# A change to a kernel

A Trainium2 kernel in Tile for eight cores. Each change is traced through the code before it is run; then its result is given, and at the end why.

## The inputs

From the reference program:

~~~python
kernel_name = 'mk_hybrid_d1_jaxref_r8_ca2995'
~~~

The reference program's inputs, by name, type and shape, before any split over the cores:

~~~text
L0_attn_a_x: bfloat16 [4, 1024, 128]
L0_attn_a_Wq: bfloat16 [128, 128]
L0_attn_a_Wk: bfloat16 [128, 128]
L0_attn_a_Wv: bfloat16 [128, 128]
L0_attn_a_Wo: bfloat16 [128, 128]
L0_attn_b_Wq: bfloat16 [128, 128]
L0_attn_b_bq: bfloat16 [128]
L0_attn_b_Wk: bfloat16 [128, 128]
L0_attn_b_bk: bfloat16 [128]
L0_attn_b_Wv: bfloat16 [128, 128]
L0_attn_b_bv: bfloat16 [128]
L0_attn_b_Wa: bfloat16 [16, 128]
L0_attn_b_ba: bfloat16 [16]
L0_attn_b_Wb: bfloat16 [16, 128]
L0_attn_b_bb: bfloat16 [16]
L0_attn_b_conv_q: bfloat16 [128, 1, 4]
L0_attn_b_conv_k: bfloat16 [128, 1, 4]
L0_attn_b_conv_v: bfloat16 [128, 1, 4]
L0_attn_b_Wo: bfloat16 [128, 128]
L0_attn_b_bo: bfloat16 [128]
L0_ffn_gate_w: bfloat16 [128, 8]
L0_ffn_w1: bfloat16 [8, 128, 256]
L0_ffn_w2: bfloat16 [8, 256, 128]
L0_ffn_w3: bfloat16 [8, 128, 256]
~~~

## The kernel

This version passes the check below. Parts that the changes do not touch are left out, as marked.

~~~python
import contextlib
import numpy as np
import ml_dtypes
import concourse.bass as bass
import concourse.tile as tile
from concourse import mybir
BF = mybir.dt.bfloat16
F32 = mybir.dt.float32
FP = mybir.dt.float16
ACT = mybir.ActivationFunctionType
OP = mybir.AluOpType
AX = mybir.AxisListType
def input_shard_spec():
    return {"L0_attn_a_x": (("core_a", "core_b"), None, None)}
def _pack(d, dt):
    offs, cols, o = {}, [], 0
    for k, v in d.items():
        offs[k] = (o, v.shape[1])
        cols.append(v)
        o += v.shape[1]
    return np.concatenate(cols, 1).astype(dt), offs
def _constants():
    bf = {"ident": np.eye(128)}
    cb = np.zeros((128, 512))
    for h in range(16):
        g, j = divmod(h, 4)
        cb[h * 8:h * 8 + 8, g * 128 + j * 32:g * 128 + j * 32 + 8] = np.eye(8) - 0.125
    bf["cb"] = cb
    bmq = np.zeros((128, 128))
    bmk = np.zeros((128, 128))
    selc = np.zeros((128, 4))
    for j in range(4):
        bmq[32 * j:32 * j + 8, 32 * j + 8:32 * j + 10] = 1.0
        bmk[32 * j:32 * j + 8, 32 * j + 8] = 1.0
        selc[32 * j + 8, j] = 1.0
    bf["bmq"] = bmq
    bf["bmk"] = bmk
    bf["selc"] = selc
    bf["bo"] = np.kron(np.eye(16), np.ones((8, 8)))
    bf["j8z"] = np.concatenate([np.tile(np.eye(8), (16, 1)), np.zeros((128, 8))], 1)
# ... lines 41 to 46 left out
    f = {"ident": np.eye(128), "j8": np.tile(np.eye(8), (16, 1)),
         "mhalf": np.full((128, 8), -0.5), "half": np.full((128, 8), 0.5), "ee": np.full((128, 8), np.e)}
    km = np.zeros((128, 128))
    qv = np.zeros((128, 1))
    kv = np.zeros((128, 1))
    for j in range(4):
        km[32 * j + 8, 32 * j + 9] = -1.0
        km[32 * j + 8, 32 * j + 10] = -3.5
        qv[32 * j + 10] = 1.0
        kv[32 * j + 9] = -3.5
        kv[32 * j + 10] = 88.0
    f.update(km=km, qvec=qv, kvec=kv)
    core = np.zeros((8, 128, 32), np.float32)
    for r in range(8):
        core[r, :, r ^ 1] = float(r & 1)
        core[r, :, 8 + (r ^ 1)] = float(1 - (r & 1))
    return _pack(bf, ml_dtypes.bfloat16) + _pack(f, np.float32) + (core.reshape(1024, 32), se.astype(ml_dtypes.bfloat16))
def kernel(tc, ins, outs):
    nc = tc.nc
    V, S, G, T = nc.vector, nc.scalar, nc.gpsimd, nc.tensor
# ... lines 67 to 71 left out
    EPS = 1e-5
# ... lines 73 to 75 left out
    cp = es.enter_context(tc.tile_pool(name="const", bufs=1))
    wp = es.enter_context(tc.tile_pool(name="work", bufs=1))
    sp = es.enter_context(tc.tile_pool(name="small", bufs=4))
    x = [wp.tile([128, 4, 128], BF, name="x%d" % i) for i in range(2)]
# ... lines 80 to 82 left out
    cst = cp.tile([128, blob.shape[1]], BF, name="cst")
    wa = [cp.tile([128, 128], BF, name="wa%d" % i) for i in range(4)]
    S.dma_start(out=wa[0][:], in_=ins["L0_attn_a_Wq"][:, :])
    S.dma_start(out=cst[:], in_=cb_d[:, :])
    S.dma_start(out=wa[1][:], in_=ins["L0_attn_a_Wk"][:, :])
    cstf = cp.tile([128, fblob.shape[1]], F32, name="cstf")
    S.dma_start(out=cstf[:], in_=fb_d[:, :])
    S.dma_start(out=wa[2][:], in_=ins["L0_attn_a_Wv"][:, :])
    S.dma_start(out=wa[3][:], in_=ins["L0_attn_a_Wo"][:, :])
    def C(k):
        o, n = offs[k]
        return cst[:, o:o + n]
    def CF(k):
        o, n = foffs[k]
        return cstf[:, o:o + n]
    vv = wp.tile([128, 8, 16, 32], FP, name="vv")
    G.memset(vv[:], 1.0)
    Q = nc.sync
    gw = cp.tile([128, 8], BF, name="gw")
    Q.dma_start(out=gw[:], in_=ins["L0_ffn_gate_w"][:, :])
    w1 = cp.tile([128, 8, 256], BF, name="w1")
    w3 = cp.tile([128, 8, 256], BF, name="w3")
    w2 = cp.tile([128, 8, 2, 128], BF, name="w2")
# ... lines 106 to 108 left out
    sele = cp.tile([8, 1024], BF, name="sele")
    Q.dma_start(out=sele[:], in_=se_d[:, :])
    ctab = cp.tile([128, 32], F32, name="ctab")
    Q.dma_start(out=ctab[:], in_=core_d[bass.ds(pid * 128, 128), :])
    wb = cp.tile([128, 4, 128], BF, name="wb")
    for i, k in enumerate(("Wq", "Wk", "Wv", "Wo")):
        Q.dma_start(out=wb[:, i, :], in_=ins["L0_attn_b_" + k][:, :])
    wab = cp.tile([16, 2, 128], BF, name="wab")
    Q.dma_start(out=wab[:, 0, :], in_=ins["L0_attn_b_Wa"][:, :])
    Q.dma_start(out=wab[:, 1, :], in_=ins["L0_attn_b_Wb"][:, :])
    bias_bf = cp.tile([128, 16], BF, name="bias_bf")
# ... lines 120 to 123 left out
    gbias = cp.tile([16, 2], BF, name="gbias")
    Q.dma_start(out=gbias[:, 0:1], in_=ins["L0_attn_b_ba"][:].unsqueeze(1))
    Q.dma_start(out=gbias[:, 1:2], in_=ins["L0_attn_b_bb"][:].unsqueeze(1))
    borow = cp.tile([1, 128], BF, name="borow")
    Q.dma_start(out=borow[:], in_=ins["L0_attn_b_bo"][:].unsqueeze(0))
    ident = C("ident")
    idt = cp.tile([128, 128], FP, name="idt")
    identh = idt[:]
    nident = cp.tile([128, 128], BF, name="nident")
    ones = cp.tile([128, 128], BF, name="ones")
    G.memset(ones[:], 1.0)
    def layernorm(srcs, dsts, tag, mid=None):
        n = len(srcs)
        mv = sp.tile([128, n, 2], F32, name="mv", tag="mv" + tag, bufs=1)
        for k in range(n):
            st = sp.tile([128, 6], F32, name="bst", tag="bst")
            V.bn_stats(out=st[:], in_=srcs[k])
            V.bn_aggr(out=mv[:, k, :], in_=st[:])
        rs = sp.tile([128, n], F32, name="rs", tag="rs" + tag, bufs=1)
        V.tensor_scalar(out=rs[:], in0=mv[:, :, 1], scalar1=EPS, scalar2=None, op0=OP.add)
        G.tensor_tensor(out=rs[:], in0=rs[:], in1=CF("mhalf")[:, 0:n], op=OP.pow)
        if mid:
            mid()
        for k in range(n):
            V.tensor_scalar(out=dsts[k], in0=srcs[k], scalar1=mv[:, k, 0:1], scalar2=rs[:, k:k + 1],
                            op0=OP.subtract, op1=OP.mult)
    x1 = wp.tile([128, 4, 128], F32, name="x1")
    x2 = wp.tile([128, 4, 128], F32, name="x2")
    wbT = cp.tile([128, 3, 128], BF, name="wbT")
    woT = cp.tile([128, 128], BF, name="woT")
    gateT = cp.tile([128, 2, 128], BF, name="gateT")
    bias = cp.tile([128, 16], F32, name="bias")
    gb = cp.tile([128, 2], F32, name="gb")
    dconv = cp.tile([128, 12, 128], BF, name="dconv")
    be8 = cp.tile([128, 8, 128], BF, name="be8")
    xn = [wp.tile([128, 4, 128], FP, name="xn%d" % i) for i in range(2)]
    xnT = [wp.tile([128, 512], FP, name="xnT%d" % i) for i in range(2)]
    wqT = wp.tile([128, 512], FP, name="wqT")
    wkT = wp.tile([128, 512], FP, name="wkT")
    wvT = wp.tile([128, 128], BF, name="wvT")
    qT = [wp.tile([128, 512], FP, name="qT%d" % g) for g in range(4)]
    kT = [wp.tile([128, 1024], FP, name="kT%d" % g) for g in range(4)]
    wopad = wp.tile([128, 4, 4, 32], BF, name="wopad")
    wopT = wp.tile([128, 4, 128], BF, name="wopT")
    G.memset(wopad[:], 0.0)
    G.tensor_copy(out=wopad[:, :, :, 16:24], in_=wa[3][:].rearrange("p (g j d) -> p g j d", g=4, j=4))
    G.tensor_copy(out=wopad[:, :, :, 0:8], in_=wa[3][:].rearrange("p (g j d) -> p g j d", g=4, j=4))
    oT = wp.tile([128, 4, 512], FP, name="oT")
    recs = wp.tile([128, 4, 16], F32, name="recs")
    with tc.tile_pool(name="attA", bufs=1) as ap, tc.psum_pool(name="psA", bufs=1) as pp, \
            tc.manual_schedule(engines={mybir.EngineType.PE, mybir.EngineType.Activation, mybir.EngineType.DVE}):
        def misc(shape, dt=F32, name="ms"):
            return pp.tile(shape, dt, name=name, tag="ms", bufs=1)
        def pkt():
            return pp.tile([128, 2, 512], F32, name="pk", tag="pk", bufs=1)
        def trans(i, eng):
            pt = pp.tile([128, 4, 128], FP, name="ptr", tag="sc", bufs=2)
            for k in range(4):
                T.transpose(pt[:, k, :], xn[i][:, k, :], identh)
            if eng is S:
                S.copy(out=xnT[i][:], in_=pt[:])
            else:
                V.tensor_copy(out=xnT[i][:], in_=pt[:])
        layernorm([x[0][:, k, :] for k in range(4)], [xn[0][:, k, :] for k in range(4)], "a0", mid=lambda: V.tensor_copy(out=idt[:], in_=ident))
        ps = misc([128, 512])
        T.matmul(ps[:], lhsT=wa[0][:], rhs=C("cb"), start=True, stop=True)
        S.copy(out=wqT[:], in_=ps[:])
        pk = pkt()
        T.matmul(pk[:, 0, :], lhsT=wa[1][:], rhs=C("cb"), start=True, stop=True)
        S.copy(out=wkT[:], in_=pk[:, 0, :])
        T.matmul(pk[:, 1, 0:128], lhsT=wa[2][:], rhs=ident, start=True, stop=True)
        S.copy(out=wvT[:], in_=pk[:, 1, 0:128])
        trans(0, S)
        layernorm([x[1][:, k, :] for k in range(4)], [xn[1][:, k, :] for k in range(4)], "a1")
        trans(1, V)
        def kbias(g, km):
            pv = misc([128, 1])
            T.matmul(pv[:], lhsT=CF("km"), rhs=km, start=True, stop=True)
            kb = ap.tile([128, 1], F32, name="kb", tag="kb", bufs=2)
            V.tensor_tensor(out=kb[:], in0=pv[:], in1=CF("kvec"), op=OP.add)
            return kb
        def project0():
            r7 = float(1.0 / np.sqrt(7.0))
            sq = ap.tile([128, 3, 512], FP, name="sq", tag="sq", bufs=2)
            km = ap.tile([128, 3], F32, name="km0")
            pk = pkt()
            ps = misc([128, 512])
            for i in range(2):
                T.matmul(pk[:, i, :], lhsT=wkT[:, 0:128], rhs=xnT[i][:], start=True, stop=True)
                S.activation(out=sq[:, 1 + i, :], in_=pk[:, i, :], func=ACT.Square, scale=r7)
            T.matmul(ps[:], lhsT=wqT[:, 0:128], rhs=xnT[0][:], start=True, stop=True)
            S.activation(out=sq[:, 0, :], in_=ps[:], func=ACT.Square, scale=r7)
            for i in range(2):
                T.matmul(pk[:, i, :], lhsT=C("bmk"), rhs=sq[:, 1 + i, :], start=False, stop=True, skip_group_check=True)
                V.tensor_reduce(out=km[:, i:i + 1], in_=pk[:, i, :], op=OP.max, axis=AX.X)
            V.tensor_tensor(out=km[:, 2:3], in0=km[:, 0:1], in1=km[:, 1:2], op=OP.max)
            T.matmul(ps[:], lhsT=C("bmq"), rhs=sq[:, 0, :], start=False, stop=True, skip_group_check=True)
            S.activation(out=qT[0][:], in_=ps[:], func=ACT.Identity, bias=CF("qvec"))
            kb = kbias(0, km[:, 2:3])
            V.tensor_scalar(out=kT[0][:, 0:256], in0=pk[:, 0, 0:256], scalar1=kb[:], scalar2=None, op0=OP.add)
            V.tensor_scalar(out=kT[0][:, 256:512], in0=pk[:, 0, 256:512], scalar1=kb[:], scalar2=None, op0=OP.add)
            return lambda: V.tensor_scalar(out=kT[0][:, 512:1024], in0=pk[:, 1, :], scalar1=kb[:], scalar2=None, op0=OP.add)
        def project(g):
            ps = misc([128, 512])
            T.matmul(ps[:], lhsT=wqT[:, g * 128:(g + 1) * 128], rhs=xnT[0][:], start=True, stop=True)
            pk = pkt()
            for i in range(2):
                T.matmul(pk[:, i, :], lhsT=wkT[:, g * 128:(g + 1) * 128], rhs=xnT[i][:], start=True, stop=True)
            sq = ap.tile([128, 3, 512], FP, name="sq", tag="sq", bufs=2)
            s7 = ap.tile([128, 3, 512], FP, name="s7", tag="s7", bufs=2)
            V.tensor_scalar(out=s7[:, 0, :], in0=ps[:], scalar1=float(1.0 / 7.0), scalar2=None, op0=OP.mult)
            V.tensor_tensor(out=sq[:, 0, :], in0=ps[:], in1=s7[:, 0, :], op=OP.mult)
            yield
            V.tensor_scalar(out=s7[:, 1:3, :], in0=pk[:], scalar1=float(1.0 / 7.0), scalar2=None, op0=OP.mult)
            V.tensor_tensor(out=sq[:, 1:3, :], in0=pk[:], in1=s7[:, 1:3, :], op=OP.mult)
            yield
            T.matmul(ps[:], lhsT=C("bmq"), rhs=sq[:, 0, :], start=False, stop=True, skip_group_check=True)
            V.tensor_scalar(out=qT[g][:], in0=ps[:], scalar1=CF("qvec"), scalar2=None, op0=OP.add)
            yield
            yield
            for i in range(2):
                T.matmul(pk[:, i, :], lhsT=C("bmk"), rhs=sq[:, 1 + i, :], start=False, stop=True, skip_group_check=True)
            km = ap.tile([128, 1], F32, name="km", tag="km", bufs=2)
            V.tensor_reduce(out=km[:], in_=pk[:].rearrange("p a b -> p (a b)"), op=OP.max, axis=AX.X)
            yield
            yield
            kb = kbias(g, km[:])
            V.tensor_scalar(out=kT[g][:], in0=pk[:].rearrange("p a b -> p (a b)"), scalar1=kb[:], scalar2=None, op0=OP.add)
        def values(i):
            ps = misc([128, 512])
            for kt in range(4):
                T.matmul(ps[:, kt * 128:(kt + 1) * 128], lhsT=xnT[i][:, kt * 128:(kt + 1) * 128], rhs=wvT[:], start=True, stop=True)
            pv = ps[:].rearrange("p (t h d) -> p t h d", t=4, d=8)
            V.tensor_copy(out=vv[:, 4 * i:4 * i + 4, :, 0:8], in_=pv)
            V.tensor_tensor(out=vv[:, 4 * i:4 * i + 4, :, 16:24], in0=pv, in1=vv[:, 4 * i:4 * i + 4, :, 0:8], op=OP.subtract)
            yield
        def prep_wo():
            ps = misc([128, 4, 128])
            for g in range(4):
                T.matmul(ps[:, g, :], lhsT=wopad[:, g, :, :], rhs=ident, start=True, stop=True)
            V.tensor_copy(out=wopT[:], in_=ps[:])
            yield
        def prep_b():
            ps = misc([128, 4, 128])
            for i in range(4):
                T.matmul(ps[:, i, :], lhsT=wb[:, i, :], rhs=ident, start=True, stop=True)
            V.tensor_copy(out=wbT[:], in_=ps[:, 0:3, :])
            V.tensor_copy(out=woT[:], in_=ps[:, 3, :])
            yield
            ps = misc([128, 512])
            for i in range(2):
                T.matmul(ps[:, i * 128:(i + 1) * 128], lhsT=wab[:, i, :], rhs=C("rep")[0:16, :], start=True, stop=True)
            T.matmul(ps[:, 256:258], lhsT=C("rep")[0:16, :], rhs=gbias[:], start=True, stop=True)
            V.tensor_copy(out=gateT[:], in_=ps[:, 0:256].rearrange("p (a b) -> p a b", a=2))
            V.tensor_copy(out=gb[:], in_=ps[:, 256:258])
            V.tensor_scalar(out=nident[:], in0=ident, scalar1=-1.0, scalar2=None, op0=OP.mult)
            yield
        CH = 2
        units = [(g, kt, j) for g in range(4) for kt in range(8) for j in range(4)]
        av = {}
        done = []
        def finish_group(g):
            asb = ap.tile([128, 512], FP, name="asb", tag="asb", bufs=2)
            V.tensor_scalar(out=asb[:], in0=av[g][:], scalar1=float(2.0 ** -10), scalar2=None, op0=OP.mult)
            yield
            pd = misc([128, 4, 4])
            for k in range(4):
                T.matmul(pd[:, k, :], lhsT=asb[:, k * 128:(k + 1) * 128], rhs=C("selc"), start=True, stop=True)
            V.reciprocal(out=recs[:, g, :], in_=pd[:].rearrange("p a b -> p (a b)"))
            rh = ap.tile([128, 16, 2], BF, name="rh", tag="rh", bufs=2)
            V.tensor_copy(out=rh[:, :, 0], in_=recs[:, g, :])
            V.tensor_tensor(out=rh[:, :, 1], in0=recs[:, g, :], in1=rh[:, :, 0], op=OP.subtract)
            rx = ap.tile([128, 2, 16, 32], BF, name="rx", tag="rx", bufs=2)
            for i in range(2):
                V.tensor_copy(out=rx[:, i], in_=rh[:, :, i].unsqueeze(2).to_broadcast([128, 16, 32]))
            yield
            yield
            pr = misc([128, 4, 128])
            for k in range(4):
                for i in range(2):
                    T.matmul(pr[:, k, :], lhsT=rx[:, i, 4 * k:4 * k + 4, :].rearrange("p a b -> p (a b)"), rhs=ident,
                             start=(i == 0), stop=(i == 1))
            V.tensor_tensor(out=oT[:, g, :], in0=asb[:], in1=pr[:].rearrange("p a b -> p (a b)"), op=OP.mult)
            yield
        def flush(items):
            for (g, kt, j, pt, idx) in items:
                if (kt, j) == (0, 0):
                    av[g] = pp.tile([128, 512], F32, name="av", tag="av", bufs=1)
                T.matmul(av[g][32 * j:32 * j + 32, :], lhsT=vv[:, kt, 4 * g + j, :], rhs=pt[:, idx, :],
                         start=(kt == 0), stop=(kt == 7), tile_position=(0, 32 * j))
                if (kt, j) == (7, 3):
                    done.append(g)
        late = project0()
        bg = []
        def step():
            while bg:
                try:
                    next(bg[0])
                    return
                except StopIteration:
                    bg.pop(0)
        def late_k():
            late()
            yield
        bg += [late_k(), values(0), values(1), project(1), prep_wo(), project(2), prep_b(), project(3)]
        pending = []
        for ci, c0 in enumerate(range(0, len(units), CH)):
            us = units[c0:c0 + CH]
            ps = pp.tile([128, CH, 512], F32, name="sc", tag="sc", bufs=2)
            for idx, (g, kt, j) in enumerate(us):
                T.matmul(ps[:, idx, :], lhsT=kT[g][32 * j:32 * j + 32, kt * 128:(kt + 1) * 128],
                         rhs=qT[g][32 * j:32 * j + 32, :], start=True, stop=True, tile_position=(32 * j, 0))
            pt = ap.tile([128, CH, 512], FP, name="pt", tag="pt", bufs=7)
            S.activation(out=pt[:, 0:len(us), :], in_=ps[:, 0:len(us), :], func=ACT.Exp, scale=0.125)
            pending += [(g, kt, j, pt, idx) for idx, (g, kt, j) in enumerate(us)]
            if ci % 2 == 1 and len(pending) >= 8:
                flush(pending[:4])
                pending = pending[4:]
            if done:
                bg.insert(1 if bg and ci % 16 not in (1, 3) else 0, finish_group(done.pop(0)))
            step()
        while pending:
            flush(pending[:4])
            pending = pending[4:]
        while bg:
            step()
        for _ in finish_group(3):
            pass
        po = misc([128, 4, 128])
        for k in range(4):
            for g in range(4):
                T.matmul(po[:, k, :], lhsT=oT[:, g, k * 128:(k + 1) * 128], rhs=wopT[:, g, :], start=(g == 0), stop=(g == 3))
        V.tensor_tensor(out=x1[:], in0=po[:], in1=x[0][:], op=OP.add)
    G.tensor_copy(out=bias[:, 0:3], in_=bias_bf[:, 0:3])
    G.tensor_copy(out=bias[:, 4:16], in_=bias_bf[:, 4:16])
    for i in range(12):
        G.tensor_scalar(out=dconv[:, i, :], in0=ident, scalar1=bias[:, 4 + i:5 + i], scalar2=1.0, op0=OP.mult, op1=OP.mult)
    for e in range(8):
        G.tensor_scalar(out=be8[:, e, :], in0=C("bo"), scalar1=CF("j8")[:, e:e + 1], scalar2=1.0, op0=OP.mult, op1=OP.mult)
    gwf = cp.tile([128, 8], F32, name="gwf")
    G.tensor_copy(out=gwf[:], in_=gw[:])
    m2 = [cp.tile([128, 4, 8], F32, name="m2_%d" % i) for i in range(2)]
    for m in m2:
        G.memset(m[:], -3.0e38)
    def ffn(xi, write, tag, m2):
        with tc.tile_pool(name="ffn" + tag, bufs=1) as ap, tc.psum_pool(name="psF" + tag, bufs=1) as pp:
            def misc(shape, dt=F32):
                return pp.tile(shape, dt, name="ms", tag="ms", bufs=1)
            xf = ap.tile([128, 4, 128], F32, name="xf")
            layernorm([xi[:, k, :] for k in range(4)], [xf[:, k, :] for k in range(4)], "f" + tag)
            xfT = ap.tile([128, 512], F32, name="xfT")
            xbT = ap.tile([128, 512], FP, name="xbT")
            xr = ap.tile([128, 2, 8, 256], FP, name="xr")
            pt = misc([128, 4, 128])
            for k in range(4):
                T.transpose(pt[:, k, :], xf[:, k, :], CF("ident"))
            V.tensor_copy(out=xfT[:], in_=pt[:])
            S.copy(out=xbT[:], in_=pt[:])
            pl = misc([128, 4, 8])
            for k in range(4):
                T.matmul(pl[:, k, :], lhsT=xfT[:, k * 128:(k + 1) * 128], rhs=gwf[:], start=True, stop=True)
            lg = ap.tile([128, 4, 8], F32, name="lg")
# ... lines 386 to 388 left out
            def up(n):
                hf, e = units[n]
                pa = pp.tile([128, 2, 256], F32, name="pa", tag="pa", bufs=2)
                for f in range(2):
                    T.matmul(pa[:, f, :], lhsT=w1[:, e, f * 128:(f + 1) * 128], rhs=xbT[:, hf * 256:(hf + 1) * 256], start=True, stop=True)
                sa = ap.tile([128, 2, 256], BF, name="sa", tag="sa", bufs=6)
                S.activation(out=sa[:], in_=pa[:], func=ACT.Silu)
                sas[n] = sa
            for n in range(4):
                up(n)
            m8 = ap.tile([128, 4, 8], F32, name="m8")
            rp = ap.tile([128, 4, 8], F32, name="rp")
            for k in range(4):
                V.max(out=m8[:, k, :], in_=lg[:, k, :])
            d = ap.tile([128, 4], F32, name="d")
            V.tensor_tensor(out=d[:], in0=m8[:, :, 1], in1=m8[:, :, 0], op=OP.subtract)
            ww = ap.tile([128, 4], F32, name="ww")
            G.tensor_tensor(out=ww[:], in0=CF("ee")[:, 0:4], in1=d[:], op=OP.pow)
            V.tensor_copy(out=m2[:, :, 0:2], in_=m8[:, :, 0:2])
            for k in range(4):
                V.match_replace(out=rp[:, k, :], in_to_replace=m2[:, k, :], in_values=lg[:, k, :], imm_value=-1.0e30)
            is1 = ap.tile([128, 4, 8], F32, name="is1")
            V.tensor_tensor(out=is1[:], in0=lg[:], in1=m8[:, :, 0:1].to_broadcast([128, 4, 8]), op=OP.is_equal)
            sl = ap.tile([128, 4, 8], F32, name="sl")
            V.tensor_scalar(out=sl[:], in0=rp[:], scalar1=-1.0e29, scalar2=None, op0=OP.is_lt)
            gg = ap.tile([128, 3, 4], F32, name="gg")
            V.tensor_scalar(out=gg[:, 2, :], in0=ww[:], scalar1=1.0, scalar2=None, op0=OP.add)
            V.reciprocal(out=gg[:, 0, :], in_=gg[:, 2, :])
            V.tensor_tensor(out=gg[:, 1, :], in0=gg[:, 0, :], in1=ww[:], op=OP.mult)
            V.tensor_tensor(out=gg[:, 2, :], in0=gg[:, 0, :], in1=gg[:, 1, :], op=OP.subtract)
            V.tensor_tensor(out=is1[:], in0=is1[:], in1=gg[:, 2, :].unsqueeze(2).to_broadcast([128, 4, 8]), op=OP.mult)
            V.tensor_tensor(out=is1[:], in0=is1[:], in1=gg[:, 1, :].unsqueeze(2).to_broadcast([128, 4, 8]), op=OP.add)
            rt = ap.tile([128, 4, 8], FP, name="rt")
            V.tensor_tensor(out=rt[:], in0=is1[:], in1=sl[:], op=OP.mult)
# ... lines 423 to 425 left out
            rtT = ap.tile([8, 512], FP, name="rtT")
            V.tensor_copy(out=rtT[:], in_=prt[:])
            def route(n):
                hf, e = units[n]
                pb = pp.tile([128, 2, 256], F32, name="pb", tag="pb", bufs=4)
                for i in range(2):
                    T.matmul(pb[:, i, :], lhsT=sele[:, (e + i) * 128:(e + i + 1) * 128], rhs=rtT[:, hf * 256:(hf + 1) * 256], start=True, stop=True)
                xs = xbT[:, hf * 256:(hf + 1) * 256].unsqueeze(1).to_broadcast([128, 2, 256])
                if n % 4 == 0:
                    V.tensor_tensor(out=xr[:, hf, e:e + 2, :], in0=xs, in1=pb[:], op=OP.mult)
                else:
                    rb = ap.tile([128, 2, 256], FP, name="rb", tag="rb", bufs=2)
                    S.copy(out=rb[:], in_=pb[:])
                    V.tensor_tensor(out=xr[:, hf, e:e + 2, :], in0=xs, in1=rb[:], op=OP.mult)
            route(0)
            route(2)
            py = pp.tile([128, 4, 128], F32, name="py", tag="py")
            hs = {}
            def down(n):
                hf, e = units[n]
                h = hs.pop(n)
                for k in range(2):
                    for f in range(2):
                        T.matmul(py[:, 2 * hf + k, :], lhsT=h[:, f, k * 128:(k + 1) * 128], rhs=w2[:, e, f, :],
                                 start=(e == 0 and f == 0 and k == 0 and hf == 0), stop=(e == 7 and f == 1), skip_group_check=True)
                if e == 7:
                    write(hf, py[:, 2 * hf:2 * hf + 2, :])
            for n, (hf, e) in enumerate(units):
                pb = pp.tile([128, 2, 256], F32, name="pb", tag="pb", bufs=4)
                for f in range(2):
                    T.matmul(pb[:, f, :], lhsT=w3[:, e, f * 128:(f + 1) * 128], rhs=xr[:, hf, e, :], start=True, stop=True)
                h = ap.tile([128, 2, 256], BF, name="h", tag="h", bufs=3)
                V.tensor_tensor(out=h[:], in0=sas.pop(n)[:], in1=pb[:], op=OP.mult)
                hs[n] = h
                if n + 4 < 16:
# ... lines 461 to 466 left out
    def w1out(hf, py):
        V.tensor_tensor(out=x2[:, 2 * hf:2 * hf + 2, :], in0=py, in1=x1[:, 2 * hf:2 * hf + 2, :], op=OP.add)
    ffn(x1, w1out, "1", m2[0])
    x3 = wp.tile([128, 4, 128], F32, name="x3")
    CC, NT, SG, J = 8, 64, 8, 8
    with tc.tile_pool(name="attB", bufs=1) as ap, tc.psum_pool(name="psB", bufs=1) as pp:
        def pj(shape=[128, 512], dt=F32):
            return pp.tile(shape, dt, name="pj", tag="pj", bufs=3)
        def pc(shape, dt=F32):
            return pp.tile(shape, dt, name="pc", tag="pc", bufs=2)
        def tcv(t):
            return t.rearrange("p (t c) -> p t c", t=CC)
        xb = ap.tile([128, 4, 128], FP, name="xb")
        layernorm([x2[:, k, :] for k in range(4)], [xb[:, k, :] for k in range(4)], "b")
        xbT = ap.tile([128, 512], FP, name="xbTb")
        edge = ap.tile([128, 4], FP, name="edge")
        halo = ap.tile([128, 8, 4], FP, name="halo")
        u = [ap.tile([128, 515], BF, name="u%d" % i) for i in range(3)]
        qkr = [ap.tile([128, CC, NT], F32, name="qkr%d" % i) for i in range(2)]
        qkv = [ap.tile([128, CC, NT], FP if i < 2 else BF, name="qkv%d" % i) for i in range(3)]
        aT = ap.tile([128, CC, NT], F32, name="aT")
        bT = ap.tile([128, CC, NT], F32, name="bT")
        hx = ap.tile([128, 4], FP, name="hx")
# ... lines 490 to 492 left out
        V.tensor_copy(out=edge[:, 0:2], in_=pt[:, 3, 126:128])
        V.tensor_copy(out=edge[:, 2:4], in_=pt[:, 0, 0:2])
# ... lines 495 to 498 left out
        V.tensor_copy(out=xbT[:], in_=pt[:])
        for i in (1, 0, 2):
            ps = pj()
            T.matmul(ps[:], lhsT=wbT[:, i, :], rhs=xbT[:], start=True, stop=True)
            S.activation(out=u[i][:, 2:514], in_=ps[:], func=ACT.Silu, bias=bias[:, i:i + 1])
        flags = ap.tile([128, 2], F32, name="flags")
        V.tensor_reduce(out=flags[:], in_=ctab[:, 0:16].rearrange("p (a b) -> p a b", a=2), op=OP.add, axis=AX.X)
        hp = ap.tile([128, 4, 8], F32, name="hp")
        for i in range(2):
            V.tensor_tensor(out=hp[:, 2 * i:2 * i + 2, :], in0=halo[:, :, 2 * i:2 * i + 2].rearrange("p r f -> p f r"),
                            in1=ctab[:, 8 * i:8 * i + 8].unsqueeze(1).to_broadcast([128, 2, 8]), op=OP.mult)
        hs = ap.tile([128, 4], F32, name="hs")
        V.tensor_reduce(out=hs[:], in_=hp[:], op=OP.add, axis=AX.X)
        V.tensor_copy(out=hx[:], in_=hs[:])
        ph = pc([128, 3, 4])
        hu = ap.tile([128, 3, 4], F32, name="hu")
        for i in (1, 0, 2):
            T.matmul(ph[:, i, :], lhsT=wbT[:, i, :], rhs=hx[:], start=True, stop=True)
            S.activation(out=hu[:, i, :], in_=ph[:, i, :], func=ACT.Silu, bias=bias[:, i:i + 1])
            V.tensor_scalar(out=u[i][:, 0:2], in0=hu[:, i, 0:2], scalar1=flags[:, 0:1], scalar2=None, op0=OP.mult)
            V.tensor_scalar(out=u[i][:, 514:515], in0=hu[:, i, 2:3], scalar1=flags[:, 1:2], scalar2=None, op0=OP.mult)
        for i in (1, 0, 2):
            ps = pj()
            for t in range(4):
                T.matmul(ps[:], lhsT=dconv[:, 4 * i + t, :], rhs=u[i][:, t:t + 512], start=(t == 0), stop=(t == 3))
            S.activation(out=(qkr[i] if i < 2 else qkv[i])[:].rearrange("p t c -> p c t"), in_=ps[:].rearrange("p (c t) -> p c t", t=CC), func=ACT.Silu)
        for i, dst in ((0, aT), (1, bT)):
            ps = pj()
            T.matmul(ps[:], lhsT=gateT[:, i, :], rhs=xbT[:], start=True, stop=True)
            S.activation(out=dst[:].rearrange("p t c -> p c t"), in_=ps[:].rearrange("p (c t) -> p c t", t=CC),
                         func=ACT.Sigmoid, bias=gb[:, i:i + 1])
        nrm = ap.tile([128, 2, 4], F32, name="nrm")
        pn = pc([128, 2, 4])
        for i in (1, 0):
            sq = ap.tile([128, 512], BF, name="sqb", tag="sqb", bufs=2)
            r = qkr[i][:].rearrange("p t c -> p (t c)")
            V.tensor_tensor(out=sq[:], in0=r, in1=r, op=OP.mult)
            for k in range(4):
                T.matmul(pn[:, i, k:k + 1], lhsT=sq[:, k * 128:(k + 1) * 128], rhs=ones[:, 0:1], start=True, stop=True)
        V.tensor_copy(out=nrm[:], in_=pn[:])
        n8 = nrm[:].rearrange("p a b -> p (a b)")
        G.tensor_tensor(out=n8, in0=n8, in1=CF("half"), op=OP.pow)
        V.tensor_scalar(out=n8, in0=n8, scalar1=1e-6, scalar2=None, op0=OP.add)
        V.reciprocal(out=n8, in_=n8)
        for i in (1, 0):
            ps = pj([128, 4, 128])
            for k in range(4):
                T.matmul(ps[:, k, :], lhsT=nrm[:, i, k:k + 1].to_broadcast([128, 128]), rhs=CF("ident"), start=True, stop=True)
            V.tensor_tensor(out=qkv[i][:].rearrange("p t c -> p (t c)"), in0=qkr[i][:].rearrange("p t c -> p (t c)"),
                            in1=ps[:].rearrange("p a b -> p (a b)"), op=OP.mult)
# ... lines 549 to 552 left out
        dec = ap.tile([128, CC * 576], F32, name="dec")
        def decv(o):
            return dec[:, (CC - 1 - o) * 512:(CC - 1 - o) * 512 + (CC - o) * NT]
        G.tensor_copy(out=decv(0), in_=b2)
        for o in range(1, CC):
            G.tensor_tensor(out=decv(o), in0=a2[:, o * NT:], in1=decv(o - 1)[:, 0:(CC - o) * NT], op=OP.mult)
        gam = ap.tile([128, 512], F32, name="gam")
        V.tensor_copy(out=gam[:, 0:NT], in_=a2[:, 0:NT])
        for t in range(1, CC):
            V.tensor_tensor(out=gam[:, t * NT:(t + 1) * NT], in0=gam[:, (t - 1) * NT:t * NT], in1=a2[:, t * NT:(t + 1) * NT], op=OP.mult)
        A = ap.tile([128, CC, 512], FP, name="A")
        X = [ap.tile([128, CC, NT], F32, name="X%d" % i) for i in range(2)]
        DKK = ap.tile([128, CC, 512], FP, name="DKK")
        QB = ap.tile([128, 8, 512], FP, name="QB")
        for o in range(1, CC):
            n = (CC - o) * NT
            pr = ap.tile([128, 512], FP, name="pr", tag="pr", bufs=4)
# ... lines 570 to 573 left out
        for d in range(8):
            ps = pj()
            T.matmul(ps[:], lhsT=be8[:, d, :], rhs=q, start=True, stop=True)
            S.copy(out=QB[:, d, :], in_=ps[:])
        V.tensor_tensor(out=X[1][:], in0=tcv(gam[:]), in1=qkv[1][:], op=OP.mult)
        S.copy(out=X[0][:], in_=qkv[2][:])
        DK = ap.tile([128, CC, NT], FP, name="DK")
        V.tensor_tensor(out=DK[:], in0=dec[:].rearrange("p (t x) -> p t x", x=576)[:, :, 0:NT], in1=qkv[1][:], op=OP.mult)
# ... lines 582 to 584 left out
        t1 = ap.tile([128, NT, 8], F32, name="t1")
        G.tensor_tensor(out=t1[:], in0=CF("j8").unsqueeze(1).to_broadcast([128, NT, 8]),
                        in1=gam[:, 7 * NT:].unsqueeze(2).to_broadcast([128, NT, 8]), op=OP.mult)
        def subst(w):
            for i in range(CC - 1):
                n = CC - 1 - i
                tmp = ap.tile([128, CC - 1, NT], F32, name="tmp", tag="tmp", bufs=2)
                V.tensor_tensor(out=tmp[:, 0:n], in0=A[:, 1:CC - i, i * NT:(i + 1) * NT],
                                in1=X[w][:, i:i + 1].to_broadcast([128, n, NT]), op=OP.mult)
                V.tensor_tensor(out=X[w][:, i + 1:], in0=X[w][:, i + 1:], in1=tmp[:, 0:n], op=OP.subtract)
        W = ap.tile([128, CC, NT], FP, name="W")
        TV = ap.tile([128, CC, NT], BF, name="TV")
        MM = ap.tile([128, J, SG, 8], BF, name="MM")
        NN = ap.tile([128, J, SG, 16], BF, name="NN")
        G.memset(NN[:], 0.0)
        def outer(lhs, other, dt, write):
            acc = pp.tile([128, NT, 8], F32, name="pacc", tag="pacc", bufs=2)
            pms = []
            for e in range(8):
                ps = pj()
                T.matmul(ps[:], lhsT=be8[:, e, :], rhs=lhs, start=True, stop=True)
                if e % 2 == 0:
                    pm = ap.tile([128, 2, CC, NT], dt, name="pm", tag="pm", bufs=3)
                    pms.append(pm)
                if e in (1, 4, 6):
                    V.tensor_tensor(out=pm[:, e % 2], in0=tcv(ps[:]), in1=other, op=OP.mult)
                else:
                    eb = ap.tile([128, 512], dt, name="eb", tag="eb", bufs=3)
                    S.copy(out=eb[:], in_=ps[:])
                    V.tensor_tensor(out=pm[:, e % 2], in0=tcv(eb[:]), in1=other, op=OP.mult)
                if e % 2 == 1:
                    for t in range(CC):
                        T.matmul(acc[:, :, e - 1:e + 1].rearrange("p c e -> p e c"), lhsT=ident, rhs=pm[:, :, t, :], start=(e == 1 and t == 0), stop=(t == 7), skip_group_check=True)
            write(acc)
        subst(1)
        V.tensor_copy(out=W[:], in_=X[1][:])
# ... lines 621 to 624 left out
        V.tensor_copy(out=TV[:], in_=X[0][:])
        EM = [ap.tile([128, SG, 128], BF, name="EM%d" % j) for j in range(J)]
        def expand(dst, src):
            V.tensor_tensor(out=dst.rearrange("p s (h e) -> p s h e", e=8), in0=src.unsqueeze(2).to_broadcast([128, SG, 16, 8]),
                            in1=C("bo").rearrange("p (h e) -> p h e", e=8).unsqueeze(1).to_broadcast([128, SG, 16, 8]), op=OP.mult)
        outer(TV[:].rearrange("p t c -> p (t c)"), DK[:], BF,
              lambda acc: V.tensor_copy(out=NN[:, :, :, 8:16].rearrange("p j s e -> p s j e"), in_=acc[:].rearrange("p (s j) e -> p s j e", s=SG)))
        PS = ap.tile([128, 2, SG, 16], BF, name="PS")
# ... lines 633 to 643 left out
        EPt = ap.tile([128, SG, 128], BF, name="EPt")
        EP = ap.tile([128, SG, 128], BF, name="EP")
        expand(EPt[:], Pend[:, :, 0:8])
        Ssg = ap.tile([128, SG + 1, 8], BF, name="Ssg")
# ... lines 648 to 656 left out
        po = pp.tile([128, 512], F32, name="po", tag="po", bufs=1)
        TV2 = TV[:].rearrange("p t c -> p (t c)")
        W2 = W[:].rearrange("p t c -> p (t c)")
        def offset_out(o, a, b, idm, start, stop):
            n = (CC - o) * NT
            pr = ap.tile([128, 512], BF, name="pr2", tag="pr", bufs=4)
            V.tensor_tensor(out=pr[:, 0:n], in0=a[:, o * NT:], in1=b[:, 0:n], op=OP.mult)
            ps = pj()
            T.matmul(ps[:, 0:n], lhsT=C("bo"), rhs=pr[:, 0:n], start=True, stop=True)
            ob = ap.tile([128, 512], BF, name="ob", tag="ob", bufs=3)
            V.tensor_tensor(out=ob[:, 0:n], in0=ps[:, 0:n], in1=DKK[:, o, 0:n], op=OP.mult)
            T.matmul(po[:, o * NT:], lhsT=idm, rhs=ob[:, 0:n], start=start, stop=stop, skip_group_check=True)
        def seg_chain(n, work):
            for s in range(n):
                ps = pc([128, 8])
                T.matmul(ps[:], lhsT=ident, rhs=Pend[:, s, 8:16], start=True, stop=False, skip_group_check=True)
                T.matmul(ps[:], lhsT=EP[:, s, :], rhs=Ssg[:, s, :], start=False, stop=True, skip_group_check=True)
                S.copy(out=Ssg[:, s + 1, :], in_=ps[:])
                if work and s in work:
                    work[s]()
        lw = {s: (lambda o=s: offset_out(o, q, TV2, ident, o == 0, False)) for s in range(4)}
        seg_chain(SG, lw)
        rec = ap.tile([128, 8, 8], BF, name="rec")
# ... lines 680 to 685 left out
        rpx = ap.tile([128, 8, 8], F32, name="rpx")
        V.tensor_tensor(out=rpx[:], in0=rec[:].rearrange("p r f -> p f r"), in1=ctab[:, 0:8].unsqueeze(1).to_broadcast([128, 8, 8]), op=OP.mult)
        s0 = ap.tile([128, 8], F32, name="s0")
        V.tensor_reduce(out=s0[:], in_=rpx[:], op=OP.add, axis=AX.X)
        V.tensor_copy(out=Ssg[:, 0, :], in_=s0[:])
        seg_chain(SG - 1, {0: lambda: offset_out(6, q, TV2, ident, False, False), 1: lambda: offset_out(7, q, TV2, ident, False, False)})
        St = [ap.tile([128, SG, 8], BF, name="St%d" % j) for j in range(J)]
        Sall = ap.tile([128, 8, J, SG], BF, name="Sall")
        z = ap.tile([128, CC, NT], BF, name="z")
        zp = ap.tile([128, 8, CC, NT], BF, name="zp")
# ... lines 696 to 705 left out
        pz = pp.tile([128, 512], F32, name="pz", tag="pacc", bufs=2)
# ... lines 707 to 710 left out
        S.copy(out=z[:].rearrange("p t c -> p (t c)"), in_=pz[:])
        zg = ap.tile([128, 512], BF, name="zg")
        z2 = z[:].rearrange("p t c -> p (t c)")
        V.tensor_tensor(out=zg[:], in0=pz[:], in1=gam[:], op=OP.mult)
# ... lines 715 to 717 left out
        OT = ap.tile([128, 512], BF, name="OT")
        V.tensor_copy(out=OT[:].rearrange("p (c t) -> p t c", t=CC), in_=tcv(po[:]))
        pf = pp.tile([128, 4, 128], F32, name="pf", tag="pacc", bufs=2)
# ... lines 721 to 723 left out
        V.tensor_tensor(out=x3[:], in0=pf[:], in1=x2[:], op=OP.add)
    mine = wp.tile([128, 4, 128], BF, name="mine")
    every = [wp.tile([128, 8, 256], BF, name="every%d" % i) for i in range(2)]
    of = outs[0][:, :, :].rearrange("b s e -> (b s) e").rearrange("(r k p) e -> p r k e", p=128, k=4)
    def w2out(hf, py):
        m = mine[:, 2 * hf:2 * hf + 2, :]
        V.tensor_tensor(out=m, in0=py, in1=x3[:, 2 * hf:2 * hf + 2, :], op=OP.add)
        with tc.collective(replica_groups=[list(range(8))], shared_outs=[every[hf][:]], sems=1) as cc:
            (rv,) = cc.sems
            cc.remote_dma_broadcast_einops(every[hf][:], m.rearrange("p a b -> p (a b)"), remote_sem=rv, repeat="R p f -> S p R f")
            cc.wait_inc(rv, 16, acquire=[every[hf][:]])
        ev = every[hf][:].rearrange("p r (k e) -> p r k e", k=2)
        nc.sync.dma_start(out=of[:, :, 2 * hf, :], in_=ev[:, :, 0, :])
        (S if hf else nc.sync).dma_start(out=of[:, :, 2 * hf + 1, :], in_=ev[:, :, 1, :])
# ... lines 738 to 740 left out
~~~

## The check

Each version is built for the chip and then run in the instruction-level simulator with its race detector on. The run must end, and the outputs must be finite and agree with the reference within bounds. A version can fail by a data race, a semaphore race, a deadlock, NaN or inf, wrong values, a read of memory that it has not written, or a refusal by the build. The simulator fills memory that was never written with NaN and refuses most reads of bytes that still belong to an earlier tile. Tile gives a tile its slot at its first write; tiles of one tag take their slots in the order in which the code first writes them, while other ready work may be reordered; a deadlock over slots is found when the kernel is built. The race detector takes semaphore waits and drains, with what follows from them, as order. Queue order serves between TensorE's matmuls and transposes, except in the row-tile case below; on another engine it does not order a compute instruction's write after an earlier compute instruction's read, whatever the distance. It also counts as data races, when nothing orders them, two engines on one PSUM bank and 32-partition quadrant, reads included; two matmuls from different row tiles of one tiling mode into one bank and quadrant; and two Pool instructions in which different Q7 cores both read or both write the same 16 partitions, the cores being counted from each operand's start partition. A wait on an engine's compute instruction covers its earlier compute instructions. Most reads of SBUF or PSUM bytes last written under another tensor's name are refused, padding included.

## Change 1, to the kernel above

~~~diff
--- before.py
+++ after.py
@@ -132,6 +132,22 @@
     nident = cp.tile([128, 128], BF, name="nident")
     ones = cp.tile([128, 128], BF, name="ones")
     G.memset(ones[:], 1.0)
+    def ln_stats(srcs, tag):
+        n = len(srcs)
+        mv = sp.tile([128, n, 2], F32, name="mv", tag="mv" + tag, bufs=1)
+        st = sp.tile([128, n, 6], F32, name="bst", tag="bst" + tag, bufs=1)
+        for k in range(n):
+            V.bn_stats(out=st[:, k, :], in_=srcs[k])
+        for k in range(n):
+            V.bn_aggr(out=mv[:, k, :], in_=st[:, k, :])
+        rs = sp.tile([128, n], F32, name="rs", tag="rs" + tag, bufs=1)
+        V.tensor_scalar(out=rs[:], in0=mv[:, :, 1], scalar1=EPS, scalar2=None, op0=OP.add)
+        G.tensor_tensor(out=rs[:], in0=rs[:], in1=CF("mhalf")[:, 0:n], op=OP.pow)
+        return mv, rs
+    def ln_apply(mv, rs, srcs, dsts):
+        for k in range(len(srcs)):
+            V.tensor_scalar(out=dsts[k], in0=srcs[k], scalar1=mv[:, k, 0:1], scalar2=rs[:, k:k + 1],
+                            op0=OP.subtract, op1=OP.mult)
     def layernorm(srcs, dsts, tag, mid=None):
         n = len(srcs)
         mv = sp.tile([128, n, 2], F32, name="mv", tag="mv" + tag, bufs=1)
@@ -165,13 +181,10 @@
     kT = [wp.tile([128, 1024], FP, name="kT%d" % g) for g in range(4)]
     wopad = wp.tile([128, 4, 4, 32], BF, name="wopad")
     wopT = wp.tile([128, 4, 128], BF, name="wopT")
-    G.memset(wopad[:], 0.0)
-    G.tensor_copy(out=wopad[:, :, :, 16:24], in_=wa[3][:].rearrange("p (g j d) -> p g j d", g=4, j=4))
-    G.tensor_copy(out=wopad[:, :, :, 0:8], in_=wa[3][:].rearrange("p (g j d) -> p g j d", g=4, j=4))
     oT = wp.tile([128, 4, 512], FP, name="oT")
     recs = wp.tile([128, 4, 16], F32, name="recs")
     with tc.tile_pool(name="attA", bufs=1) as ap, tc.psum_pool(name="psA", bufs=1) as pp, \
-            tc.manual_schedule(engines={mybir.EngineType.PE, mybir.EngineType.Activation, mybir.EngineType.DVE}):
+            tc.manual_schedule(engines={mybir.EngineType.PE, mybir.EngineType.Activation, mybir.EngineType.DVE, mybir.EngineType.Pool}):
         def misc(shape, dt=F32, name="ms"):
             return pp.tile(shape, dt, name=name, tag="ms", bufs=1)
         def pkt():
@@ -184,18 +197,26 @@
                 S.copy(out=xnT[i][:], in_=pt[:])
             else:
                 V.tensor_copy(out=xnT[i][:], in_=pt[:])
-        layernorm([x[0][:, k, :] for k in range(4)], [xn[0][:, k, :] for k in range(4)], "a0", mid=lambda: V.tensor_copy(out=idt[:], in_=ident))
+        lnf = []
+        for i in range(2):
+            xs = [x[i][:, k, :] for k in range(4)]
+            lnf.append(ln_stats(xs, "a%d" % i) + (xs, [xn[i][:, k, :] for k in range(4)]))
+            if i == 0:
+                V.tensor_copy(out=idt[:], in_=ident)
+        ln_apply(*lnf[0])
         ps = misc([128, 512])
-        T.matmul(ps[:], lhsT=wa[0][:], rhs=C("cb"), start=True, stop=True)
-        S.copy(out=wqT[:], in_=ps[:])
+        T.matmul(ps[:], lhsT=wa[1][:], rhs=C("cb"), start=True, stop=True)
+        S.copy(out=wkT[:], in_=ps[:])
         pk = pkt()
-        T.matmul(pk[:, 0, :], lhsT=wa[1][:], rhs=C("cb"), start=True, stop=True)
-        S.copy(out=wkT[:], in_=pk[:, 0, :])
+        T.matmul(pk[:, 0, :], lhsT=wa[0][:], rhs=C("cb"), start=True, stop=True)
+        S.copy(out=wqT[:], in_=pk[:, 0, :])
         T.matmul(pk[:, 1, 0:128], lhsT=wa[2][:], rhs=ident, start=True, stop=True)
         S.copy(out=wvT[:], in_=pk[:, 1, 0:128])
         trans(0, S)
-        layernorm([x[1][:, k, :] for k in range(4)], [xn[1][:, k, :] for k in range(4)], "a1")
-        trans(1, V)
+        ln_apply(*lnf[1])
+        G.memset(wopad[:], 0.0)
+        G.tensor_copy(out=wopad[:, :, :, 16:24], in_=wa[3][:].rearrange("p (g j d) -> p g j d", g=4, j=4))
+        G.tensor_copy(out=wopad[:, :, :, 0:8], in_=wa[3][:].rearrange("p (g j d) -> p g j d", g=4, j=4))
         def kbias(g, km):
             pv = misc([128, 1])
             T.matmul(pv[:], lhsT=CF("km"), rhs=km, start=True, stop=True)
@@ -208,17 +229,20 @@
             km = ap.tile([128, 3], F32, name="km0")
             pk = pkt()
             ps = misc([128, 512])
-            for i in range(2):
-                T.matmul(pk[:, i, :], lhsT=wkT[:, 0:128], rhs=xnT[i][:], start=True, stop=True)
-                S.activation(out=sq[:, 1 + i, :], in_=pk[:, i, :], func=ACT.Square, scale=r7)
+            T.matmul(pk[:, 0, :], lhsT=wkT[:, 0:128], rhs=xnT[0][:], start=True, stop=True)
+            S.activation(out=sq[:, 1, :], in_=pk[:, 0, :], func=ACT.Square, scale=r7)
             T.matmul(ps[:], lhsT=wqT[:, 0:128], rhs=xnT[0][:], start=True, stop=True)
             S.activation(out=sq[:, 0, :], in_=ps[:], func=ACT.Square, scale=r7)
-            for i in range(2):
-                T.matmul(pk[:, i, :], lhsT=C("bmk"), rhs=sq[:, 1 + i, :], start=False, stop=True, skip_group_check=True)
-                V.tensor_reduce(out=km[:, i:i + 1], in_=pk[:, i, :], op=OP.max, axis=AX.X)
-            V.tensor_tensor(out=km[:, 2:3], in0=km[:, 0:1], in1=km[:, 1:2], op=OP.max)
+            trans(1, V)
+            T.matmul(pk[:, 1, :], lhsT=wkT[:, 0:128], rhs=xnT[1][:], start=True, stop=True)
+            S.activation(out=sq[:, 2, :], in_=pk[:, 1, :], func=ACT.Square, scale=r7)
+            T.matmul(pk[:, 0, :], lhsT=C("bmk"), rhs=sq[:, 1, :], start=False, stop=True, skip_group_check=True)
+            V.tensor_reduce(out=km[:, 0:1], in_=pk[:, 0, :], op=OP.max, axis=AX.X)
             T.matmul(ps[:], lhsT=C("bmq"), rhs=sq[:, 0, :], start=False, stop=True, skip_group_check=True)
             S.activation(out=qT[0][:], in_=ps[:], func=ACT.Identity, bias=CF("qvec"))
+            T.matmul(pk[:, 1, :], lhsT=C("bmk"), rhs=sq[:, 2, :], start=False, stop=True, skip_group_check=True)
+            V.tensor_reduce(out=km[:, 1:2], in_=pk[:, 1, :], op=OP.max, axis=AX.X)
+            V.tensor_tensor(out=km[:, 2:3], in0=km[:, 0:1], in1=km[:, 1:2], op=OP.max)
             kb = kbias(0, km[:, 2:3])
             V.tensor_scalar(out=kT[0][:, 0:256], in0=pk[:, 0, 0:256], scalar1=kb[:], scalar2=None, op0=OP.add)
             V.tensor_scalar(out=kT[0][:, 256:512], in0=pk[:, 0, 256:512], scalar1=kb[:], scalar2=None, op0=OP.add)
@@ -234,6 +258,7 @@
             V.tensor_scalar(out=s7[:, 0, :], in0=ps[:], scalar1=float(1.0 / 7.0), scalar2=None, op0=OP.mult)
             V.tensor_tensor(out=sq[:, 0, :], in0=ps[:], in1=s7[:, 0, :], op=OP.mult)
             yield
+            yield
             V.tensor_scalar(out=s7[:, 1:3, :], in0=pk[:], scalar1=float(1.0 / 7.0), scalar2=None, op0=OP.mult)
             V.tensor_tensor(out=sq[:, 1:3, :], in0=pk[:], in1=s7[:, 1:3, :], op=OP.mult)
             yield
@@ -249,6 +274,8 @@
             yield
             kb = kbias(g, km[:])
             V.tensor_scalar(out=kT[g][:], in0=pk[:].rearrange("p a b -> p (a b)"), scalar1=kb[:], scalar2=None, op0=OP.add)
+            projected.add(g)
+            yield
         def values(i):
             ps = misc([128, 512])
             for kt in range(4):
@@ -257,11 +284,13 @@
             V.tensor_copy(out=vv[:, 4 * i:4 * i + 4, :, 0:8], in_=pv)
             V.tensor_tensor(out=vv[:, 4 * i:4 * i + 4, :, 16:24], in0=pv, in1=vv[:, 4 * i:4 * i + 4, :, 0:8], op=OP.subtract)
             yield
+            yield
         def prep_wo():
             ps = misc([128, 4, 128])
             for g in range(4):
                 T.matmul(ps[:, g, :], lhsT=wopad[:, g, :, :], rhs=ident, start=True, stop=True)
             V.tensor_copy(out=wopT[:], in_=ps[:])
+            yield
             yield
         def prep_b():
             ps = misc([128, 4, 128])
@@ -269,6 +298,7 @@
                 T.matmul(ps[:, i, :], lhsT=wb[:, i, :], rhs=ident, start=True, stop=True)
             V.tensor_copy(out=wbT[:], in_=ps[:, 0:3, :])
             V.tensor_copy(out=woT[:], in_=ps[:, 3, :])
+            yield
             yield
             ps = misc([128, 512])
             for i in range(2):
@@ -282,10 +312,9 @@
         units = [(g, kt, j) for g in range(4) for kt in range(8) for j in range(4)]
         av = {}
         done = []
+        asbs = {}
         def finish_group(g):
-            asb = ap.tile([128, 512], FP, name="asb", tag="asb", bufs=2)
-            V.tensor_scalar(out=asb[:], in0=av[g][:], scalar1=float(2.0 ** -10), scalar2=None, op0=OP.mult)
-            yield
+            asb = asbs[g]
             pd = misc([128, 4, 4])
             for k in range(4):
                 T.matmul(pd[:, k, :], lhsT=asb[:, k * 128:(k + 1) * 128], rhs=C("selc"), start=True, stop=True)
@@ -313,22 +342,32 @@
                          start=(kt == 0), stop=(kt == 7), tile_position=(0, 32 * j))
                 if (kt, j) == (7, 3):
                     done.append(g)
+                    asbs[g] = ap.tile([128, 512], FP, name="asb", tag="asb", bufs=2)
+                    V.tensor_scalar(out=asbs[g][:], in0=av[g][:], scalar1=float(2.0 ** -10), scalar2=None, op0=OP.mult)
         late = project0()
         bg = []
+        started = []
         def step():
             while bg:
                 try:
                     next(bg[0])
+                    started[:] = [1]
                     return
                 except StopIteration:
                     bg.pop(0)
+                    started.clear()
         def late_k():
             late()
             yield
-        bg += [late_k(), values(0), values(1), project(1), prep_wo(), project(2), prep_b(), project(3)]
+        plan = {0: [late_k(), values(0), values(1), project(1)], 1: [project(2), prep_wo()], 2: [project(3)], 3: [prep_b()]}
+        projected = {0}
         pending = []
         for ci, c0 in enumerate(range(0, len(units), CH)):
             us = units[c0:c0 + CH]
+            if ci % 16 == 0:
+                bg += plan[ci // 16]
+            while us[0][0] not in projected:
+                step()
             ps = pp.tile([128, CH, 512], F32, name="sc", tag="sc", bufs=2)
             for idx, (g, kt, j) in enumerate(us):
                 T.matmul(ps[:, idx, :], lhsT=kT[g][32 * j:32 * j + 32, kt * 128:(kt + 1) * 128],
@@ -339,9 +378,9 @@
             if ci % 2 == 1 and len(pending) >= 8:
                 flush(pending[:4])
                 pending = pending[4:]
+            step()
             if done:
-                bg.insert(1 if bg and ci % 16 not in (1, 3) else 0, finish_group(done.pop(0)))
-            step()
+                bg.insert(1 if started else 0, finish_group(done.pop(0)))
         while pending:
             flush(pending[:4])
             pending = pending[4:]
~~~

### Trace

1. Hunks in order.
 - `ln_stats`/`ln_apply`: new helpers, with tags `mva0/1`, `bsta0/1`, `rsa0/1`, each bufs=1.
 - `wopad` memset and copies: moved inside the attention scope. Pool joins the `manual_schedule` engines.
 - Prologue: both statistics come first, then apply 0. `wkT` now goes through `ms` and `wqT` through `pk[:,0]`.
 - `project0`: `trans(1, V)` now sits inside it, and the matmuls are reordered.
 - `project`, `values`, `prep_wo`, `prep_b`: extra yields; `projected.add(g)`.
 - `finish_group`/`flush`: the `asb` copy of `av[g]` moves into `flush`.
 - Loop: `plan` per group, a `started` flag, a `while ... not in projected` guard, and the insert comes after `step()`.

2. New statistics tile. `st` is [128,4,6] F32, 96 bytes per partition for each tag. `bn_stats` writes `st[:, k, :]` for k=0..3, and each `bn_aggr` reads only its own k. `rs` reads `mv[:, :, 1]` after all four are written. The tags `a0` and `a1` are distinct, so the pair held in `lnf` does not share a slot and neither waits for the other's `ln_apply`. Growth is under 200 bytes plus padding, too small to need a sum.

3. Does the fixed order across four engines form a cycle in the prologue?
 - VectorE: stats 0, `idt`, stats 1, apply 0, apply 1, copy of `xnT[1]`.
 - Pool: pow 0, pow 1, memset, two copies.
 Pow 0 needs the `rs` add of stats 0 and `cstf`, whose DMA is issued before the scope. Apply 0 needs pow 0, which stands first among Pool's scope work. The Pool copies need `wa[3]`, whose DMA is issued before the scope. Every edge points backward in the code, so no cycle is visible.

4. `wopad`: who writes it before `prep_wo` reads it? `G.memset(wopad[:], 0.0)` covers all of it, then columns 16:24 and 0:8 are filled. All three are traced before `prep_wo` runs and the tile is the same, so Tile records the cross-engine dependency. All operands are in SBUF and start at partition 0, so core k meets its own 16 partitions in each instruction.

5. Swapped weights. `ps` is [128,512] in `ms` and receives `wa[1]`·`cb`, which becomes `wkT`. `pk[:,0,:]` receives `wa[0]`, which becomes `wqT`. Names, shapes and readers agree: `project0` uses `wkT` for keys and `wqT` for the query. Not a transposition error.

6. `project0` accumulation: does the moved work clear bits that a `start=False` matmul relies on?
 - `pk[:,0]` is written with start=True over all 512 columns. The next writes go to `ps`, to `ptr` in tag `sc`, and to `pk[:,1]`, all in other banks.
 - The Trainium skill's PSUM page says that a starting matmul clears only its own 2 KiB bank, on the quadrants written. So the `bmk` matmul into `pk[:,0]` adds.
 - `ps` sees nothing between its start and the `bmq` matmul; `pk[:,1]` likewise.
 `sq[:,1]` and `sq[:,2]` are each read after their Square. `xnT[1]` is copied by VectorE before the key matmul that reads it, and `xn[1]` was applied earlier.

7. Slots in the prologue. `ms`: the `wkT` tile, then project0's `ps`, then `pv`. `kbias` comes after the `qT[0]` activation, the last reader of `ps`. `pk`: the weight tile is read by two ScalarE copies before project0's first write. `sc`: `ptr0`, `ptr1`, then the first score tile takes the slot of `ptr0`, read by then. `pk` from project0 is held until `late`, at ci 0.

8. Generator schedule by hand. `project` yields 8 times: one, the added one, one after the `pk` square, two, two, and the final one.
 - Group 0: ci 0 late; 1–2 values(0); 3–4 values(1); 5–12 project(1), adding 1 to `projected` at ci 12. At ci 13 the list empties and `started` clears.
 - Group 1: ci 16–23 project(2). At ci 17 the flush takes units 28..31, so `done=[0]`; `started` is [1] and the insert goes to position 1. finish_group(0) runs ci 24–26, prep_wo 27–28.
 - Group 2: ci 32–39 project(3); finish_group(1) ci 40–42.
 - Group 3: ci 48–50 prep_b; finish_group(2) ci 51–53.
 The guard finds the group present at ci 16, 32 and 48, so it never spins.

9. Could two generators hold the one `ms` slot at once? `project` keeps `ps` across three yields and `pk` across seven. Insertion at 0 happens only when `started` is empty; after a `step()` that means `bg` is empty. With [1], `bg[0]` is the suspended one and the newcomer stands behind it. `flush` and the score loop use `av` and `sc` only. The suspicion of interleaved `ms` tiles fails.

10. Moved evacuation. At ci 17 PE issues units 28..31, then VectorE scales `av[0]` into `asbs[0]`. `av[1]` is first written in the flush at ci 19, so the single `av` slot is read before reuse, and Tile's release carries that wait. `asb` has two slots: `asbs[2]` is written at ci 49, and `asbs[0]` is last read at ci 26. `asbs[3]` is written in the tail flush, and `asbs[1]` finished at ci 42.

11. Tail. After ci 63, units 124..127 flush, `done=[3]`, and `asbs[3]` is set. The remaining `step()` calls add nothing. `finish_group(3)` runs explicitly, so `oT` has all four groups, and `wopT` dates from ci 27.

12. Values before use. The flush of kt 0 at ci 3 follows values(0) at ci 1. kt 4 (units 16..19) flushes at ci 11, after values(1) at ci 3. Scores for kt 4 start at ci 8, after `late` at ci 0. `prep_b` writes `wbT`, `woT`, `gateT`, `gb` and `nident` by ci 50.

13. Other rotating tags. `sq` and `s7` belong to one project at a time. `kb` of project0 is used up at ci 0, before the next at ci 12. `pt` is read at most three chunks later, within 7 slots. The row-tiled score matmuls of one chunk go to separate banks, with the Exp between reuses.

14. Weighing. No certain or possible fault was found in the printed lines. The riskiest new access is the `asb` read of `av[g]` inside `flush`, with `ms` and `pk` held across yields beside it. The slot order is closed by `bg.insert(1 if started else 0, ...)` and by the read standing before the next group's `av` tile. The change is forecast to pass, with some doubt left for the fixed Pool order.

Verdict before the run: it passes the check (chance of passing: 88 in 100).

### Result

The version passed the check.

## Why change 1 passed

A near version deadlocked:

~~~text
concourse.bass_interp.DeadlockException: Deadlock detected!
Tile av_457 (needed by I-458, InstMatmult from kernel.py::342) is waiting for a slot of tag 'av' (without tag= or offset=, a tile's tag is its name) of pool 'psA' (bufs=1); all of that tag's slots are held by av_304.
If the tiles on a line above must be live at the same time, raise bufs= for their tag or give some of them another tag.
Core 0, ins I-459, InstMatmult from kernel.py::342 deadlocked waiting for instruction I-458, InstMatmult from kernel.py::342 to start in instruction I-459
[cut]
~~~

From that version to this one:

~~~diff
--- before.py
+++ after.py
@@ -313,8 +313,7 @@
         av = {}
         done = []
+        asbs = {}
         def finish_group(g):
-            asb = ap.tile([128, 512], FP, name="asb", tag="asb", bufs=2)
-            V.tensor_scalar(out=asb[:], in0=av[g][:], scalar1=float(2.0 ** -10), scalar2=None, op0=OP.mult)
-            yield
+            asb = asbs[g]
             pd = misc([128, 4, 4])
             for k in range(4):
@@ -344,4 +343,6 @@
                 if (kt, j) == (7, 3):
                     done.append(g)
+                    asbs[g] = ap.tile([128, 512], FP, name="asb", tag="asb", bufs=2)
+                    V.tensor_scalar(out=asbs[g][:], in0=av[g][:], scalar1=float(2.0 ** -10), scalar2=None, op0=OP.mult)
         late = project0()
         bg = []
@@ -378,7 +379,7 @@
                 flush(pending[:4])
                 pending = pending[4:]
+            step()
             if done:
                 bg.insert(1 if started else 0, finish_group(done.pop(0)))
-            step()
         while pending:
             flush(pending[:4])
~~~

The riskiest place is tag `av`, which has one slot (`bufs=1`). Group 0's last flush falls at ci 17, and group 1 first writes its own `av` tile at ci 19. In this version `flush` itself emits `V.tensor_scalar(out=asbs[g][:], in0=av[g][:], ...)` as soon as `(kt, j) == (7, 3)`. The read that frees the slot therefore stands before the next `av` tile in the code.

In the near version that read was the first step of `finish_group`. With `started` set, it went in at position 1, behind the suspended `project(2)`, and was emitted only at about ci 24. PE and DVE are under `manual_schedule`. VectorE reaches the read only after the `project(2)` work before it, and from ci 19 that work (the write of `qT[2]`) needs a `bmq` matmul that PE has queued behind the first `av[1]` matmul. The message fits: `av_457`, needed by I-458, waits for the slot held by `av_304`, and I-459 waits for I-458 to start. The VectorE side is not named; it is read from the code.

The rule comes from the message and the code: in a fixed order, a one-slot tile's last read is safe when it is emitted before the next tile's first write; emitted later, it must not stand behind work that waits for something queued after that write. The earlier passing kernel was protected by `ci % 16 not in (1, 3) else 0` and the `step()` after it, which ran the read at once.

On a chip. No chip run of this version is shown, and a pass in the simulator leaves that open.

The trace in hindsight. The forecast was right. Step 10 decided it: the scale of `av[0]` at ci 17 precedes the first `av[1]` write at ci 19. Step 9 covered the `ms` and `pk` side, with three and seven yields recounted. The yield counts (8, 3 and 2), flush units 28..31 and the ci numbers of step 8 recount correctly. The result settles the doubt about the fixed Pool order for the simulator and the build. Step 10's "Tile's release carries that wait" is confirmed by the near version's message, which shows the wait for the slot.

To carry over. When background work in a manually scheduled kernel is queued behind suspended work, check for each one-slot tile that its last read is emitted before the next tile of that tag is first written.
